# A change to a kernel

A Trainium2 kernel in Tile for eight cores. Each change is traced through the code before it is run; then its result is given, and at the end why.

## The kernel

This version passes the check below.

~~~python
import numpy as np
import ml_dtypes
import concourse.bass as bass
import concourse.replica_groups as rg
from concourse import mybir
from concourse.libnrt import PhysicalAddress
F32 = mybir.dt.float32
BF = mybir.dt.bfloat16
I32 = mybir.dt.int32
ENG = mybir.EngineType
ACTF = mybir.ActivationFunctionType
ALU = mybir.AluOpType
NE = 16
def input_shard_spec():
    return {"L0_attn_x": (("core_a", "core_b", "hbm"), None, None)}
def _consts():
    p = np.arange(128)
    tok = (2 * p[None] + np.arange(2)[:, None]).reshape(-1).astype(np.float32)
    ident = np.eye(128, dtype=np.float32)
    src = (p // 16) * 16 + (p % 16 + 8) % 16
    perm = np.zeros((128, 128), np.float32)
    perm[src, p] = 1.0
    c1 = np.concatenate([ident, perm], axis=1)
    inv = 1.0 / (10000.0 ** (np.arange(0, 16, 2, dtype=np.float32) / np.float32(16)))
    ang = inv[p % 8][:, None].astype(np.float32) * tok[None]
    sgn = np.where(p % 16 < 8, -1.0, 1.0)[:, None]
    mA = (p % 32 < 16).astype(np.float32)[:, None]
    c2 = np.concatenate([np.cos(ang), np.sin(ang) * sgn, mA, 1 - mA], axis=1)
    e2 = np.zeros((128, 128), np.float32)
    e2[2] = 1.0
    e3 = np.zeros((128, 128), np.float32)
    e3[3] = 1.0
    ones = np.zeros((128, 64), np.float32)
    ones[:, 0:16] = 1.0
    ones[:, 48:64] = 1.0
    tri = (p[:, None] < p[None, :]).astype(np.float32)
    iot = np.broadcast_to(np.repeat(np.arange(64, dtype=np.float32) - 128.0, NE)[None], (128, 64 * NE))
    c3 = np.concatenate([e2, e3, ones, tri, np.ones((128, 128), np.float32)], axis=1)
    return [c.astype(ml_dtypes.bfloat16) for c in (c1, c2, c3, iot)]
def _phys(arm, k=0):
    logical0 = arm.logical - arm.logical % 8
    return rg.logical_to_physical_core_id(logical0 + k, arm.node_id_4)
def kernel(tc, ins, outs):
    nc = tc.nc
    out = outs[0]
    V, A, G, T = nc.vector, nc.scalar, nc.gpsimd, nc.tensor
    cds = [nc.inline_tensor(c, name=f"cd{i}") for i, c in enumerate(_consts())]
    x = ins["L0_attn_x"]
    xr = x[:, :, :].flatten_outer_dims().rearrange("(b p n) d -> p b n d", p=128, n=2)
    with tc.sbuf_pool(name="w", bufs=1) as w, tc.sbuf_pool(name="s", bufs=2) as s, \
         tc.psum_pool(name="pO", bufs=1) as pO, tc.psum_pool(name="pm", bufs=3) as pm:
        every = w.tile([128, 8, 2, 2, 256], BF, name="every")
        xt = w.tile([128, 4, 256], BF, name="xt")
        c1 = w.tile([128, 256], BF, name="c1")
        c2 = w.tile([128, 514], BF, name="c2")
        c3 = w.tile([128, 576], BF, name="c3")
        c4 = w.tile([128, 64, NE], BF, name="c4")
        wn = w.tile([128, 4, 2, 256], BF, name="wn")
        R = w.tile([128, 256], BF, name="R")
        gn = w.tile([16, 256], BF, name="gn")
        guw = w.tile([128, 2, NE, 256], BF, name="guw")
        dnw = w.tile([128, NE, 256], BF, name="dnw")
        gh = w.tile([128, 2, 256], BF, name="gh")
        vp = w.tile([128, 4, 8, 2, 32], BF, name="vp")
        wrm = w.tile([128, 256], BF, name="wrm")
        nhalf = w.tile([128, 2], F32, name="nhalf")
        xT = w.tile([128, 2, 512], BF, name="xT")
        WT = w.tile([128, 2, 2, 2, 2, 128], BF, name="WT")
        WT2 = w.tile([128, 2, 2, 256], BF, name="WT2")
        mk = w.tile([128, 2], F32, name="mk")
        bT = w.tile([128, 2, 4], F32, name="bT")
        bTb = w.tile([128, 2, 4], BF, name="bTb")
        brot = w.tile([128, 2, 4], F32, name="brot")
        qks = [w.tile([128, 2, 2, 256], BF, name=f"qk{b}") for b in range(2)]
        qms = [w.tile([128, 2, 2, 256], BF, name=f"qm{b}") for b in range(2)]
        Ps = [[w.tile([128, 2, 4, 512], BF, name=f"P{b}{c}") for c in range(2)] for b in range(2)]
        aTs = [w.tile([128, 2, 256], BF, name=f"aT{b}") for b in range(2)]
        rds = w.tile([128, 2, 2, 256], F32, name="rds")
        GT = w.tile([128, 2, 32], BF, name="GT")
        GWT = w.tile([128, 2, 32], BF, name="GWT")
        x1b = w.tile([128, 4, 256], BF, name="x1b")
        OH = w.tile([128, 4, 64, NE], BF, name="OH")
        OHW = w.tile([128, 4, 64, NE], BF, name="OHW")
        cw = w.tile([128, 4, NE], BF, name="cw")
        msk = w.tile([128, 4, NE], BF, name="msk")
        rstds = w.tile([128, 4], F32, name="rstds")
        eps = 1e-5
        ident = c1[:, 0:128]
        perm = c1[:, 128:256]
        cos = c2[:, 0:256]
        sin = c2[:, 256:512]
        E2 = c3[:, 0:128]
        E3 = c3[:, 128:256]
        on = c3[:, 256:320]
        tri = c3[:, 320:448]
        ones = c3[:, 448:576]
        def bank(tag):
            if tag == "O":
                return pO.tile([128, 512], F32, name="O")
            return pm.tile([128, 512], F32, name="ps")
        def loads():
            V.memset(R[:], 0.0)
            V.memset(wrm[:], 0.0)
            V.memset(gh[:], 0.0)
            V.memset(vp[:], 0.0)
            V.memset(nhalf[:], -0.5)
            def wload(eng, i, nme):
                eng.dma_start(out=wn[:, i], in_=ins[f"L0_attn_{nme}_w"][:, :].rearrange("(c p) d -> p c d", p=128))
            def xload(eng, b):
                eng.dma_start(out=xt[:, 2 * b:2 * b + 2].rearrange("p n d -> p (n d)"), in_=xr[:, b].rearrange("p n d -> p (n d)"))
            S_ = nc.sync
            S_.dma_start(out=c1[:], in_=cds[0][:, :])
            xload(S_, 0)
            wload(S_, 1, "k")
            wload(S_, 0, "q")
            S_.dma_start(out=c2[:], in_=cds[1][:, :])
            G.dma_start(out=gn[:], in_=ins["L0_ffn_gate_w"][:, :])
            for i, nme in enumerate(("q", "k", "v", "out")):
                G.dma_start(out=R[i:i + 1, :], in_=ins[f"L0_attn_{nme}_b"][:].rearrange("(o d) -> o d", o=1))
            wload(S_, 2, "v")
            S_.dma_start(out=c3[:], in_=cds[2][:, :])
            xload(S_, 1)
            wload(S_, 3, "out")
            S_.dma_start(out=c4[:].rearrange("p s e -> p (s e)"), in_=cds[3][:, :])
            for hc in range(2):
                S_.dma_start(out=guw[:, hc], in_=ins["L0_ffn_gate_up_proj"][:, hc * 128:(hc + 1) * 128, :].rearrange("e p f -> p e f"))
            S_.dma_start(out=dnw[:], in_=ins["L0_ffn_down_proj"][:, :, :].rearrange("e p f -> p e f"))
        def warm():
            A.preload_act_table_set("natural_log_exp_and_others")
            fill(bank("O"), 15)
        def fill(ps, n):
            for _ in range(n):
                T.matmul(ps[:, 0:256], wrm[:, 0:128], wrm[:], start=True, stop=True)
        def xtrans(b, eng, tag):
            ps = bank(tag)
            for ic in range(2):
                for n in range(2):
                    T.matmul(ps[:, ic * 256 + n * 128:ic * 256 + (n + 1) * 128], xt[:, 2 * b + n, ic * 128:(ic + 1) * 128], ident, start=True, stop=True)
            eng(xT[:, :, b * 256:(b + 1) * 256], ps[:].rearrange("p (a t) -> p a t", a=2))
        def wtrans(c, e0, e1):
            ps = pS.tile([128, 2, 512], F32, name="S")
            for ic in range(2):
                for m in (1, 0):
                    T.matmul(ps[:, ic, m * 256:(m + 1) * 256], wn[:, m, c, ic * 128:(ic + 1) * 128], c1[:], start=True, stop=True)
            e0(WT[:, c, 0].rearrange("p m r o -> p (m r o)"), ps[:, 0])
            e1(WT[:, c, 1].rearrange("p m r o -> p (m r o)"), ps[:, 1])
        def biases():
            V.tensor_copy(mk[:], c2[:, 512:514])
            ps = bank("ps")
            for c in range(2):
                T.matmul(ps[:, c * 4:c * 4 + 4], R[:, c * 128:(c + 1) * 128], ident[:, 0:4], start=True, stop=True)
            V.tensor_copy(bTb[:].rearrange("p a b -> p (a b)"), ps[:, 0:8])
            V.tensor_copy(bT[:].rearrange("p a b -> p (a b)"), ps[:, 0:8])
            T.matmul(ps[:, 16:24], perm, bTb[:].rearrange("p a b -> p (a b)"), start=True, stop=True)
            V.tensor_copy(brot[:].rearrange("p a b -> p (a b)"), ps[:, 16:24])
        def qkmm(b, c):
            out_ = []
            for m in (1, 0):
                ps = bank("ps")
                for rot in range(2):
                    for ic in range(2):
                        T.matmul(ps[:, rot * 256:(rot + 1) * 256], WT[:, c, ic, m, rot], xT[:, ic, b * 256:(b + 1) * 256], start=ic == 0, stop=ic == 1)
                out_.append(ps)
            return out_
        def rope(b, c, pss, early=False):
            qk, qm = qks[b], qms[b]
            for m, ps in zip((1, 0), pss):
                t1 = s.tile([128, 256], BF, name="t1")
                t2 = s.tile([128, 256], BF, name="t2")
                if early and m == 0:
                    u1 = s.tile([128, 256], BF, name="u1")
                    u2 = s.tile([128, 256], BF, name="u2")
                    A.activation(u1[:], ps[:, 0:256], ACTF.Identity, bias=bT[:, c, m:m + 1])
                    A.activation(u2[:], ps[:, 256:512], ACTF.Identity, bias=brot[:, c, m:m + 1])
                    V.tensor_tensor(t1[:], u1[:], cos, op=ALU.mult)
                    V.tensor_tensor(t2[:], u2[:], sin, op=ALU.mult)
                else:
                    V.scalar_tensor_tensor(t1[:], ps[:, 0:256], bT[:, c, m:m + 1], cos, op0=ALU.add, op1=ALU.mult)
                    V.scalar_tensor_tensor(t2[:], ps[:, 256:512], brot[:, c, m:m + 1], sin, op0=ALU.add, op1=ALU.mult)
                V.tensor_tensor(qk[:, m, c], t1[:], t2[:], op=ALU.add)
            for h in range(2):
                V.tensor_scalar(qm[:, c, h], qk[:, 0, c], mk[:, h:h + 1], None, op0=ALU.mult)
        def score(b, c, k):
            kc, jj = k // 2, k % 2
            qk, qm, P = qks[b], qms[b], Ps[b][c]
            S = pS.tile([128, 2, 512], F32, name="S")
            for j2 in range(2):
                j = jj * 2 + j2
                T.matmul(S[:, j2], qk[32 * j:32 * j + 32, 1, c, kc * 128:(kc + 1) * 128],
                         qm[32 * j:32 * j + 32, c].rearrange("p a t -> p (a t)"), start=True, stop=True)
            A.activation(P[:, kc, 2 * jj:2 * jj + 2], S[:], ACTF.Exp, scale=0.25)
        def pv(b, c):
            P = Ps[b][c]
            ps = bank("O")
            for kind in range(2):
                for kc in range(2):
                    for h in range(2):
                        first = (kc == 0 and h == 0)
                        last = (kc == 1 and h == 1)
                        for j in range(4):
                            rhs = P[:, kc, j, h * 256:(h + 1) * 256]
                            lhsT = on[:, h * 32:h * 32 + 32] if kind == 0 else vp[:, 2 * b + kc, 4 * c + j, h]
                            T.matmul(ps[32 * j:32 * j + 32, kind * 256:kind * 256 + 256], lhsT, rhs, start=first, stop=last)
            return ps
        def norm_a(b, c, ps):
            A.activation(rds[:, b, c], ps[:, 0:256], ACTF.Ln)
            A.activation(rds[:, b, c], rds[:, b, c], ACTF.Exp, scale=-1.0)
        def norm_v(b, c, ps):
            V.tensor_tensor(aTs[b][:, c], ps[:, 256:512], rds[:, b, c], op=ALU.mult)
        def wtrans2(m, tag, eng):
            ps = bank(tag)
            for ic in range(2):
                for oc in range(2):
                    T.matmul(ps[:, ic * 256 + oc * 128:ic * 256 + (oc + 1) * 128], wn[:, 2 + m, oc, ic * 128:(ic + 1) * 128], ident, start=True, stop=True)
            eng(WT2[:, m].rearrange("p a o -> p (a o)"), ps[:])
        def vproj(b, tag):
            ps = bank(tag)
            for n2 in range(2):
                n = 2 * b + n2
                o = ps[:, n2 * 256:n2 * 256 + 256]
                for ic in range(2):
                    T.matmul(o, xT[:, ic, n * 128:(n + 1) * 128], WT2[:, 0, ic], start=ic == 0, stop=False)
                T.matmul(o, E2, R[:], start=False, stop=True)
            psv = ps[:].rearrange("p (n a s d) -> p n a s d", n=2, a=8, s=2)
            for h in range(2):
                V.tensor_copy(vp[:, 2 * b:2 * b + 2, :, h, h * 16:h * 16 + 16], psv[:, :, :, h, :])
        def router_w1():
            gm = w.tile([16, 1], F32, name="gm")
            gc = w.tile([16, 256], F32, name="gc")
            V.tensor_reduce(gm[:], gn[:], axis=mybir.AxisListType.X, op=ALU.add)
            V.tensor_scalar(gm[:], gm[:], -1.0 / 256, None, op0=ALU.mult)
            V.tensor_scalar(gc[:], gn[:], gm[:], None, op0=ALU.add)
            V.tensor_copy(gh[0:16, 0], gc[:])
            V.tensor_tensor(gh[0:16, 1], gc[:], gh[0:16, 0], op=ALU.subtract)
        def router_w2():
            ps = bank("ps")
            for ic in range(2):
                for hl in range(2):
                    T.matmul(ps[:, ic * 32 + hl * 16:ic * 32 + hl * 16 + 16], gh[:, hl, ic * 128:(ic + 1) * 128], ident[:, 0:16], start=True, stop=True)
            V.tensor_copy(GT[:].rearrange("p a b -> p (a b)"), ps[:, 0:64])
        def router_w3():
            ps = bank("ps")
            for c in range(2):
                for oc in range(2):
                    T.matmul(ps[:, c * 32:c * 32 + 32], wn[:, 3, oc, c * 128:(c + 1) * 128], GT[:, oc], start=oc == 0, stop=oc == 1)
            gwf = w.tile([128, 2, 16], F32, name="gwf")
            gwh = w.tile([128, 2, 32], F32, name="gwh")
            V.tensor_copy(gwh[:].rearrange("p a b -> p (a b)"), ps[:, 0:64])
            V.tensor_tensor(gwf[:], gwh[:, :, 0:16], gwh[:, :, 16:32], op=ALU.add)
            V.tensor_copy(GWT[:, :, 0:16], gwf[:])
            V.tensor_tensor(GWT[:, :, 16:32], gwf[:], GWT[:, :, 0:16], op=ALU.subtract)
        def rsqrt(y, var, k):
            ve = s.tile([128, k], F32, name=f"ve{k}")
            V.tensor_scalar(ve[:], var, eps, None, op0=ALU.add)
            G.tensor_tensor(y, ve[:], nhalf[:, 0:k], op=ALU.pow)
        def proj(b, nb):
            aT = aTs[b]
            n0 = 2 * b
            pp, pr = nb(), nb()
            for q in range(2):
                ts = slice(q * 128, q * 128 + 128)
                o = pp[:, q * 256:q * 256 + 256]
                T.matmul(o, ident, xt[:, n0 + q], start=True, stop=False)
                T.matmul(o, E3, R[:], start=False, stop=False)
                for c in range(2):
                    T.matmul(o, aT[:, c, ts], WT2[:, 1, c], start=False, stop=c == 1)
            for q in range(2):
                n = n0 + q
                ts = slice(q * 128, q * 128 + 128)
                o = pr[:, q * 32:q * 32 + 32]
                for ic in range(2):
                    T.matmul(o, xT[:, ic, n * 128:(n + 1) * 128], GT[:, ic], start=ic == 0, stop=False)
                    T.matmul(o, bTb[:, ic, 3:4].to_broadcast([128, 128]), GT[:, ic], start=False, stop=False)
                for c in range(2):
                    T.matmul(o, aT[:, c, ts], GWT[:, c], start=False, stop=c == 1)
            return pp, pr
        def ln_router(b, pp, pr, late):
            n0 = 2 * b
            st = s.tile([128, 2, 6], F32, name="st2")
            mv = s.tile([128, 2, 2], F32, name="mv2")
            lh = s.tile([128, 2, 16], F32, name="lh")
            L = s.tile([128, 2, 24], F32, name="L")
            th = s.tile([128, 2, 24], F32, name="th")
            dn = s.tile([128, 2], F32, name="dn")
            nm = s.tile([128, 2], F32, name="nm")
            cm = s.tile([128, 2, 16], F32, name="cm")
            posm = s.tile([128, 2, 16], BF, name="posm")
            rstd = rstds[:, n0:n0 + 2]
            prl = pr[:, 0:64].rearrange("p (q e) -> p q e", q=2)
            for q in range(2):
                V.bn_stats(st[:, q], pp[:, q * 256:q * 256 + 256])
            for q in range(2):
                V.bn_aggr(mv[:, q], st[:, q])
            rsqrt(rstd, mv[:, :, 1], 2)
            V.tensor_copy(lh[:], prl[:, :, 0:16])
            V.tensor_tensor(L[:, :, 0:16], lh[:], prl[:, :, 16:32], op=ALU.add)
            for q in range(2):
                V.max(L[:, q, 16:24], L[:, q, 0:16])
            V.tensor_tensor(msk[:, n0:n0 + 2], L[:, :, 0:16], L[:, :, 17:18].to_broadcast([128, 2, 16]), op=ALU.is_ge)
            po = pr[:, 256:288]
            T.matmul(po[:, 0:16], tri, msk[:, n0], start=True, stop=True)
            T.matmul(po[:, 16:32], ones, msk[:, n0], start=True, stop=False)
            T.matmul(po[:, 16:32], tri, msk[:, n0 + 1], start=False, stop=True)
            V.scalar_tensor_tensor(nm[:], mv[:, :, 0], -1.0, rstd, op0=ALU.mult, op1=ALU.mult)
            V.tensor_scalar(x1b[:, n0], pp[:, 0:256], mv[:, 0, 0:1], rstd[:, 0:1], op0=ALU.subtract, op1=ALU.mult)
            if late:
                A.activation(x1b[:, n0 + 1], pp[:, 256:512], ACTF.Identity, scale=rstd[:, 1:2], bias=nm[:, 1:2])
            else:
                V.tensor_scalar(x1b[:, n0 + 1], pp[:, 256:512], mv[:, 1, 0:1], rstd[:, 1:2], op0=ALU.subtract, op1=ALU.mult)
            V.scalar_tensor_tensor(posm[:], msk[:, n0:n0 + 2], -128.0, po.rearrange("p (q e) -> p q e", q=2), op0=ALU.mult, op1=ALU.add)
            for q in range(2):
                V.tensor_tensor(OH[:, n0 + q], c4[:], posm[:, q].rearrange("p (o e) -> p o e", o=1).to_broadcast([128, 64, 16]), op=ALU.is_equal)
            return L, th, dn, cm, rstd
        def combine_w(b, r, tanh):
            L, th, dn, cm, rstd = r
            n0 = 2 * b
            V.tensor_tensor(L[:], L[:], rstd.rearrange("p (q o) -> p q o", o=1).to_broadcast([128, 2, 24]), op=ALU.mult)
            if tanh:
                A.activation(th[:], L[:], ACTF.Tanh, scale=0.5)
                V.tensor_scalar(th[:], th[:], 1.0, None, op0=ALU.add)
            else:
                A.activation(th[:], L[:], ACTF.Exp, scale=-1.0)
                V.tensor_scalar(th[:], th[:], 1.0, None, op0=ALU.add)
                V.reciprocal(th[:, :, 0:18], th[:, :, 0:18])
            V.tensor_tensor(dn[:], th[:, :, 16], th[:, :, 17], op=ALU.add)
            V.tensor_tensor(cm[:], th[:, :, 0:16], msk[:, n0:n0 + 2], op=ALU.mult)
            V.reciprocal(dn[:], dn[:])
            V.tensor_tensor(cw[:, n0:n0 + 2], cm[:], dn[:].rearrange("p (q o) -> p q o", o=1).to_broadcast([128, 2, 16]), op=ALU.mult)
        def ohw(b, q):
            n = 2 * b + q
            G.tensor_tensor(OHW[:, n], OH[:, n], cw[:, n].rearrange("p (o e) -> p o e", o=1).to_broadcast([128, 64, 16]), op=ALU.mult)
        yss = [w.tile([128, 8, 256], BF, name=f"ys{b}") for b in range(2)]
        oTs = [w.tile([128, 8, 256], BF, name=f"oT{b}") for b in range(2)]
        def gather(b, g, nb):
            n0 = 2 * b
            xg = s.tile([128, 2, 512], BF, name="xg")
            for hc, k in ((0, V.tensor_copy), (1, A.copy)):
                ps = nb()
                for n in range(2):
                    T.matmul(ps[:], x1b[:, n0 + n, hc * 128:(hc + 1) * 128], OH[:, n0 + n, :, 8 * g:8 * g + 8].rearrange("p s e -> p e s"), start=n == 0, stop=n == 1)
                k(xg[:, hc], ps[:])
            return xg
        def gu(b, g, xg, nb):
            pg, pu = nb(), nb()
            for f, ps in ((0, pg), (1, pu)):
                for e in range(8):
                    for hc in range(2):
                        T.matmul(ps[:, e * 64:(e + 1) * 64], guw[:, hc, 8 * g + e, f * 128:(f + 1) * 128], xg[:, hc, e * 64:(e + 1) * 64], start=hc == 0, stop=hc == 1)
            return pg, pu
        def act(pgu):
            ea = s.tile([128, 512], BF, name="ea")
            it = s.tile([128, 512], BF, name="it")
            A.activation(ea[:], pgu[0][:], ACTF.Silu)
            V.tensor_tensor(it[:], ea[:], pgu[1][:], op=ALU.mult)
            return it
        def down(b, g, it, nb):
            for pr, kk in ((0, A.copy), (1, V.tensor_copy)):
                ps = nb()
                for k in range(2):
                    for h in range(2):
                        e = pr * 4 + k * 2 + h
                        T.matmul(ps[h * 64:h * 64 + 64, k * 256:k * 256 + 256], it[:, e * 64:(e + 1) * 64], dnw[:, 8 * g + e], start=True, stop=True)
                kk(yss[b][:, g * 4 + pr * 2:g * 4 + pr * 2 + 2].rearrange("p a d -> p (a d)"), ps[:])
        def ohT(b, g, nb, k):
            n0 = 2 * b
            pb = nb()[:].bitcast(BF)
            for pr in range(4):
                for q in range(2):
                    for h in range(2):
                        e = 8 * g + 2 * pr + h
                        T.transpose(pb[h * 64:h * 64 + 64, pr * 256 + q * 128:pr * 256 + (q + 1) * 128], OHW[:, n0 + q, :, e], ident)
            k(oTs[b][:, 4 * g:4 * g + 4].rearrange("p a d -> p (a d)"), pb)
        def comb(b, q, nb):
            n = 2 * b + q
            z = nb()
            T.matmul(z[:, 0:256], ident, x1b[:, n], start=True, stop=False)
            for pr in range(8):
                T.matmul(z[:, 0:256], oTs[b][:, pr, q * 128:(q + 1) * 128], yss[b][:, pr], start=False, stop=pr == 7)
            return z
        def ln2(b, q, z):
            st = s.tile([128, 6], F32, name="st")
            mv = s.tile([128, 2], F32, name="mv")
            rstd = s.tile([128, 1], F32, name="rstd")
            V.bn_stats(st[:], z[:, 0:256])
            V.bn_aggr(mv[:], st[:])
            rsqrt(rstd[:], mv[:, 1:2], 1)
            V.tensor_scalar(every[:, 0, b, q], z[:, 0:256], mv[:, 0:1], rstd[:], op0=ALU.subtract, op1=ALU.mult)
        def send(k, b, q0, q1):
            for arm in tc.SwitchCoreId([ENG.Pool], n=128):
                r = arm.logical % 8
                phys, me = _phys(arm), _phys(arm, r)
                pa = PhysicalAddress.from_phys(phys, node_id=arm.node_id_4)
                if r != 0:
                    cc.remote_dma(every[:, r, b, q0:q1], every[:, 0, b, q0:q1], remote_sem=sems[k], pid=pa.pnc, routing_id=pa.rid,
                                  dma_engine_mask=rg.get_dma_mask_from_physical(me, phys))
                else:
                    cc.wait_entry_barrier(synchronizes=[every[:]])
                    n = sum(bin(rg.get_dma_mask_from_physical(_phys(arm, i), phys)).count("1") for i in range(1, 8))
                    cc.wait_inc(sems[k], n, acquire=[every[:, 1:8, b, q0:q1]])
        loads()
        with tc.collective(replica_groups=[list(range(8))], shared_outs=[every[:]], sems=3) as cc, \
             tc.manual_schedule(engines={ENG.PE, ENG.Activation, ENG.DVE, ENG.Pool}):
            sems = cc.sems
            CV, CA = V.tensor_copy, A.copy
            pmb = lambda: bank("ps")
            with tc.psum_pool(name="pS", bufs=2) as pS:
                warm()
                xtrans(0, CA, "ps")
                router_w1()
                wtrans(0, CA, CV)
                biases()
                p = qkmm(0, 0)
                rope(0, 0, p, True)
                wtrans(1, CA, CA)
                p = qkmm(0, 1)
                score(0, 0, 0)
                score(0, 0, 1)
                rope(0, 1, p, True)
                wtrans2(0, "ps", CV)
                score(0, 0, 2)
                xtrans(1, CV, "ps")
                score(0, 0, 3)
                vproj(0, "ps")
                score(0, 1, 0)
                p = qkmm(1, 0)
                score(0, 1, 1)
                od = pv(0, 0)
                rope(1, 0, p)
                score(0, 1, 2)
                norm_a(0, 0, od)
                norm_v(0, 0, od)
                score(0, 1, 3)
                vproj(1, "ps")
                wtrans2(1, "ps", CV)
                score(1, 0, 0)
                p = qkmm(1, 1)
                score(1, 0, 1)
                od = pv(0, 1)
                rope(1, 1, p)
                score(1, 0, 2)
                norm_a(0, 1, od)
                norm_v(0, 1, od)
                score(1, 0, 3)
                router_w2()
                router_w3()
                score(1, 1, 0)
                pp, pr = proj(0, pmb)
                score(1, 1, 1)
                od = pv(1, 0)
                score(1, 1, 2)
                norm_a(1, 0, od)
                norm_v(1, 0, od)
                r0 = ln_router(0, pp, pr, False)
                score(1, 1, 3)
                combine_w(0, r0, False)
                ohw(0, 0)
            od = pv(1, 1)
            norm_a(1, 1, od)
            A.preload_act_table_set("silu_and_others")
            with tc.psum_pool(name="pN", bufs=4, reuse_waits="tile") as pN:
                pnb = lambda: pN.tile([128, 512], F32, name="pn")
                xg0 = gather(0, 0, pmb)
                norm_v(1, 1, od)
                pp, pr = proj(1, pnb)
                p0 = gu(0, 0, xg0, pmb)
                ohw(0, 1)
                xg1 = gather(0, 1, pnb)
                r1 = ln_router(1, pp, pr, True)
                i0 = act(p0)
                p1 = gu(0, 1, xg1, pnb)
                down(0, 0, i0, pmb)
                combine_w(1, r1, True)
                ohw(1, 0)
                i1 = act(p1)
                ohw(1, 1)
                xg2 = gather(1, 0, pnb)
                down(0, 1, i1, pmb)
                p2 = gu(1, 0, xg2, pnb)
                xg3 = gather(1, 1, pnb)
                ohT(0, 0, pmb, CV)
                ohT(0, 1, pmb, CA)
                i2 = act(p2)
                p3 = gu(1, 1, xg3, pnb)
                down(1, 0, i2, pmb)
                i3 = act(p3)
                z0 = comb(0, 0, pnb)
                z1 = comb(0, 1, pnb)
                ohT(1, 0, pmb, CV)
                down(1, 1, i3, pmb)
                ohT(1, 1, pnb, CA)
                ln2(0, 0, z0)
                ln2(0, 1, z1)
                z0 = comb(1, 0, pnb)
                z1 = comb(1, 1, pnb)
                ln2(1, 0, z0)
                ln2(1, 1, z1)
                send(0, 0, 0, 2)
                send(1, 1, 0, 1)
                send(2, 1, 1, 2)
            pid = nc.sync.partition_id()
            outr = out[:, :, :].flatten_outer_dims().rearrange("(r b p n) d -> p r b n d", p=128, b=2, n=2)
            with tc.If(pid == 0):
                nc.sync.dma_start(out=outr[:, :, 0].rearrange("p r n d -> p r (n d)"), in_=every[:, :, 0].rearrange("p r n d -> p r (n d)"))
                for n in range(2):
                    nc.sync.dma_start(out=outr[:, :, 1, n], in_=every[:, :, 1, n])
~~~

## The check

Each version is built for the chip and then run in the instruction-level simulator with its race detector on. The run must end, and the outputs must be finite and agree with the reference within bounds. A version can fail by a data race, a semaphore race, a deadlock, NaN or inf, wrong values, a read of memory that it has not written, or a refusal by the build. The simulator fills memory that was never written with NaN and refuses most reads of bytes that still belong to an earlier tile. Tile gives a tile its slot at its first write; tiles of one tag take their slots in the order in which the code first writes them, while other ready work may be reordered; a deadlock over slots is found when the kernel is built.

## Change 1, to the kernel above

~~~diff
--- before.py
+++ after.py
@@ -26,17 +26,17 @@
     sgn = np.where(p % 16 < 8, -1.0, 1.0)[:, None]
     mA = (p % 32 < 16).astype(np.float32)[:, None]
     c2 = np.concatenate([np.cos(ang), np.sin(ang) * sgn, mA, 1 - mA], axis=1)
-    e2 = np.zeros((128, 128), np.float32)
-    e2[2] = 1.0
-    e3 = np.zeros((128, 128), np.float32)
-    e3[3] = 1.0
+    rows = np.zeros((128, 4, 128), np.float32)
+    for r in range(4):
+        rows[r, r] = 1.0
     ones = np.zeros((128, 64), np.float32)
     ones[:, 0:16] = 1.0
     ones[:, 48:64] = 1.0
     tri = (p[:, None] < p[None, :]).astype(np.float32)
     iot = np.broadcast_to(np.repeat(np.arange(64, dtype=np.float32) - 128.0, NE)[None], (128, 64 * NE))
-    c3 = np.concatenate([e2, e3, ones, tri, np.ones((128, 128), np.float32)], axis=1)
-    return [c.astype(ml_dtypes.bfloat16) for c in (c1, c2, c3, iot)]
+    c3 = np.concatenate([ones, tri, np.ones((128, 128), np.float32)], axis=1)
+    c0 = np.concatenate([rows.reshape(128, 512)], axis=1)
+    return [c.astype(ml_dtypes.bfloat16) for c in (c1, c2, c3, iot, c0)]
 def _phys(arm, k=0):
     logical0 = arm.logical - arm.logical % 8
     return rg.logical_to_physical_core_id(logical0 + k, arm.node_id_4)
@@ -49,11 +49,12 @@
     xr = x[:, :, :].flatten_outer_dims().rearrange("(b p n) d -> p b n d", p=128, n=2)
     with tc.sbuf_pool(name="w", bufs=1) as w, tc.sbuf_pool(name="s", bufs=2) as s, \
          tc.psum_pool(name="pO", bufs=1) as pO, tc.psum_pool(name="pm", bufs=3) as pm:
-        every = w.tile([128, 8, 2, 2, 256], BF, name="every")
+        ev = [w.tile([128, 8, 2, 256], BF, name="ev0"), w.tile([128, 8, 256], BF, name="ev1"), w.tile([128, 8, 256], BF, name="ev2")]
         xt = w.tile([128, 4, 256], BF, name="xt")
         c1 = w.tile([128, 256], BF, name="c1")
+        c0 = w.tile([128, 4, 128], BF, name="c0")
         c2 = w.tile([128, 514], BF, name="c2")
-        c3 = w.tile([128, 576], BF, name="c3")
+        c3 = w.tile([128, 320], BF, name="c3")
         c4 = w.tile([128, 64, NE], BF, name="c4")
         wn = w.tile([128, 4, 2, 256], BF, name="wn")
         R = w.tile([128, 256], BF, name="R")
@@ -68,11 +69,10 @@
         WT = w.tile([128, 2, 2, 2, 2, 128], BF, name="WT")
         WT2 = w.tile([128, 2, 2, 256], BF, name="WT2")
         mk = w.tile([128, 2], F32, name="mk")
-        bT = w.tile([128, 2, 4], F32, name="bT")
         bTb = w.tile([128, 2, 4], BF, name="bTb")
-        brot = w.tile([128, 2, 4], F32, name="brot")
-        qks = [w.tile([128, 2, 2, 256], BF, name=f"qk{b}") for b in range(2)]
-        qms = [w.tile([128, 2, 2, 256], BF, name=f"qm{b}") for b in range(2)]
+        Rr = w.tile([128, 256], BF, name="Rr")
+        qks = [[w.tile([128, 2, 256], BF, name=f"qk{b}{c}") for c in range(2)] for b in range(2)]
+        qms = [[w.tile([128, 2, 256], BF, name=f"qm{b}{c}") for c in range(2)] for b in range(2)]
         Ps = [[w.tile([128, 2, 4, 512], BF, name=f"P{b}{c}") for c in range(2)] for b in range(2)]
         aTs = [w.tile([128, 2, 256], BF, name=f"aT{b}") for b in range(2)]
         rds = w.tile([128, 2, 2, 256], F32, name="rds")
@@ -89,15 +89,17 @@
         perm = c1[:, 128:256]
         cos = c2[:, 0:256]
         sin = c2[:, 256:512]
-        E2 = c3[:, 0:128]
-        E3 = c3[:, 128:256]
-        on = c3[:, 256:320]
-        tri = c3[:, 320:448]
-        ones = c3[:, 448:576]
+        on = c3[:, 0:64]
+        tri = c3[:, 64:192]
+        ones = c3[:, 192:320]
+        E = [c0[:, r] for r in range(4)]
+        def both(t):
+            return t.rearrange("p (o t) -> p o t", o=1).to_broadcast([128, 2, 256])
         def bank(tag):
             if tag == "O":
                 return pO.tile([128, 512], F32, name="O")
             return pm.tile([128, 512], F32, name="ps")
+        act_t = []
         def loads():
             V.memset(R[:], 0.0)
             V.memset(wrm[:], 0.0)
@@ -109,24 +111,29 @@
             def xload(eng, b):
                 eng.dma_start(out=xt[:, 2 * b:2 * b + 2].rearrange("p n d -> p (n d)"), in_=xr[:, b].rearrange("p n d -> p (n d)"))
             S_ = nc.sync
+            def bload(eng, i, nme):
+                eng.dma_start(out=R[i:i + 1, :], in_=ins[f"L0_attn_{nme}_b"][:].rearrange("(o d) -> o d", o=1))
             S_.dma_start(out=c1[:], in_=cds[0][:, :])
             xload(S_, 0)
             wload(S_, 1, "k")
             wload(S_, 0, "q")
+            bload(S_, 1, "k")
+            bload(S_, 0, "q")
+            S_.dma_start(out=c0[:].rearrange("p a b -> p (a b)"), in_=cds[4][:, :])
             S_.dma_start(out=c2[:], in_=cds[1][:, :])
             G.dma_start(out=gn[:], in_=ins["L0_ffn_gate_w"][:, :])
-            for i, nme in enumerate(("q", "k", "v", "out")):
-                G.dma_start(out=R[i:i + 1, :], in_=ins[f"L0_attn_{nme}_b"][:].rearrange("(o d) -> o d", o=1))
+            bload(G, 2, "v")
+            bload(G, 3, "out")
+            xload(S_, 1)
             wload(S_, 2, "v")
             S_.dma_start(out=c3[:], in_=cds[2][:, :])
-            xload(S_, 1)
             wload(S_, 3, "out")
             S_.dma_start(out=c4[:].rearrange("p s e -> p (s e)"), in_=cds[3][:, :])
             for hc in range(2):
                 S_.dma_start(out=guw[:, hc], in_=ins["L0_ffn_gate_up_proj"][:, hc * 128:(hc + 1) * 128, :].rearrange("e p f -> p e f"))
             S_.dma_start(out=dnw[:], in_=ins["L0_ffn_down_proj"][:, :, :].rearrange("e p f -> p e f"))
         def warm():
-            A.preload_act_table_set("natural_log_exp_and_others")
+            act_t.append(A.preload_act_table_set("natural_log_exp_and_others"))
             fill(bank("O"), 15)
         def fill(ps, n):
             for _ in range(n):
@@ -138,56 +145,58 @@
                     T.matmul(ps[:, ic * 256 + n * 128:ic * 256 + (n + 1) * 128], xt[:, 2 * b + n, ic * 128:(ic + 1) * 128], ident, start=True, stop=True)
             eng(xT[:, :, b * 256:(b + 1) * 256], ps[:].rearrange("p (a t) -> p a t", a=2))
         def wtrans(c, e0, e1):
-            ps = pS.tile([128, 2, 512], F32, name="S")
+            ps = sb()
             for ic in range(2):
                 for m in (1, 0):
-                    T.matmul(ps[:, ic, m * 256:(m + 1) * 256], wn[:, m, c, ic * 128:(ic + 1) * 128], c1[:], start=True, stop=True)
-            e0(WT[:, c, 0].rearrange("p m r o -> p (m r o)"), ps[:, 0])
-            e1(WT[:, c, 1].rearrange("p m r o -> p (m r o)"), ps[:, 1])
+                    T.matmul(ps[ic][:, m * 256:(m + 1) * 256], wn[:, m, c, ic * 128:(ic + 1) * 128], c1[:], start=True, stop=True)
+            e0(WT[:, c, 0].rearrange("p m r o -> p (m r o)"), ps[0])
+            e1(WT[:, c, 1].rearrange("p m r o -> p (m r o)"), ps[1])
+        def rswap():
+            rv = R[:].rearrange("p (h a d) -> p h a d", a=2, d=8)
+            rr = Rr[:].rearrange("p (h a d) -> p h a d", a=2, d=8)
+            for a in range(2):
+                V.tensor_copy(rr[:, :, a], rv[:, :, 1 - a])
         def biases():
             V.tensor_copy(mk[:], c2[:, 512:514])
             ps = bank("ps")
             for c in range(2):
                 T.matmul(ps[:, c * 4:c * 4 + 4], R[:, c * 128:(c + 1) * 128], ident[:, 0:4], start=True, stop=True)
             V.tensor_copy(bTb[:].rearrange("p a b -> p (a b)"), ps[:, 0:8])
-            V.tensor_copy(bT[:].rearrange("p a b -> p (a b)"), ps[:, 0:8])
-            T.matmul(ps[:, 16:24], perm, bTb[:].rearrange("p a b -> p (a b)"), start=True, stop=True)
-            V.tensor_copy(brot[:].rearrange("p a b -> p (a b)"), ps[:, 16:24])
-        def qkmm(b, c):
+        def qkmm(b, c, nb):
             out_ = []
-            for m in (1, 0):
-                ps = bank("ps")
-                for rot in range(2):
+            for rot in range(2):
+                ps = nb()
+                Rm = Rr if rot else R
+                for m in (1, 0):
+                    o = ps[:, m * 256:(m + 1) * 256]
                     for ic in range(2):
-                        T.matmul(ps[:, rot * 256:(rot + 1) * 256], WT[:, c, ic, m, rot], xT[:, ic, b * 256:(b + 1) * 256], start=ic == 0, stop=ic == 1)
+                        T.matmul(o, WT[:, c, ic, m, rot], xT[:, ic, b * 256:(b + 1) * 256], start=ic == 0, stop=False)
+                    T.matmul(o, Rm[:, c * 128:(c + 1) * 128], E[m].rearrange("p (o t) -> p o t", o=1).to_broadcast([128, 2, 128]), start=False, stop=True)
                 out_.append(ps)
             return out_
         def rope(b, c, pss, early=False):
-            qk, qm = qks[b], qms[b]
-            for m, ps in zip((1, 0), pss):
-                t1 = s.tile([128, 256], BF, name="t1")
-                t2 = s.tile([128, 256], BF, name="t2")
-                if early and m == 0:
-                    u1 = s.tile([128, 256], BF, name="u1")
-                    u2 = s.tile([128, 256], BF, name="u2")
-                    A.activation(u1[:], ps[:, 0:256], ACTF.Identity, bias=bT[:, c, m:m + 1])
-                    A.activation(u2[:], ps[:, 256:512], ACTF.Identity, bias=brot[:, c, m:m + 1])
-                    V.tensor_tensor(t1[:], u1[:], cos, op=ALU.mult)
-                    V.tensor_tensor(t2[:], u2[:], sin, op=ALU.mult)
-                else:
-                    V.scalar_tensor_tensor(t1[:], ps[:, 0:256], bT[:, c, m:m + 1], cos, op0=ALU.add, op1=ALU.mult)
-                    V.scalar_tensor_tensor(t2[:], ps[:, 256:512], brot[:, c, m:m + 1], sin, op0=ALU.add, op1=ALU.mult)
-                V.tensor_tensor(qk[:, m, c], t1[:], t2[:], op=ALU.add)
+            qk, qm = qks[b][c], qms[b][c]
+            t1 = s.tile([128, 2, 256], BF, name="t1")
+            t2 = s.tile([128, 2, 256], BF, name="t2")
+            pv_ = [p_[:].rearrange("p (m t) -> p m t", m=2) for p_ in pss]
+            V.tensor_tensor(t1[:], pv_[0], both(cos), op=ALU.mult)
+            if early:
+                u2 = s.tile([128, 2, 256], BF, name="u2")
+                A.copy(u2[:], pv_[1])
+                V.tensor_tensor(t2[:], u2[:], both(sin), op=ALU.mult)
+            else:
+                V.tensor_tensor(t2[:], pv_[1], both(sin), op=ALU.mult)
+            V.tensor_tensor(qk[:], t1[:], t2[:], op=ALU.add)
             for h in range(2):
-                V.tensor_scalar(qm[:, c, h], qk[:, 0, c], mk[:, h:h + 1], None, op0=ALU.mult)
+                V.tensor_scalar(qm[:, h], qk[:, 0], mk[:, h:h + 1], None, op0=ALU.mult)
         def score(b, c, k):
             kc, jj = k // 2, k % 2
-            qk, qm, P = qks[b], qms[b], Ps[b][c]
+            qk, qm, P = qks[b][c], qms[b][c], Ps[b][c]
             S = pS.tile([128, 2, 512], F32, name="S")
             for j2 in range(2):
                 j = jj * 2 + j2
-                T.matmul(S[:, j2], qk[32 * j:32 * j + 32, 1, c, kc * 128:(kc + 1) * 128],
-                         qm[32 * j:32 * j + 32, c].rearrange("p a t -> p (a t)"), start=True, stop=True)
+                T.matmul(S[:, j2], qk[32 * j:32 * j + 32, 1, kc * 128:(kc + 1) * 128],
+                         qm[32 * j:32 * j + 32].rearrange("p a t -> p (a t)"), start=True, stop=True)
             A.activation(P[:, kc, 2 * jj:2 * jj + 2], S[:], ACTF.Exp, scale=0.25)
         def pv(b, c):
             P = Ps[b][c]
@@ -204,7 +213,7 @@
             return ps
         def norm_a(b, c, ps):
             A.activation(rds[:, b, c], ps[:, 0:256], ACTF.Ln)
-            A.activation(rds[:, b, c], rds[:, b, c], ACTF.Exp, scale=-1.0)
+            return A.activation(rds[:, b, c], rds[:, b, c], ACTF.Exp, scale=-1.0)
         def norm_v(b, c, ps):
             V.tensor_tensor(aTs[b][:, c], ps[:, 256:512], rds[:, b, c], op=ALU.mult)
         def wtrans2(m, tag, eng):
@@ -220,7 +229,7 @@
                 o = ps[:, n2 * 256:n2 * 256 + 256]
                 for ic in range(2):
                     T.matmul(o, xT[:, ic, n * 128:(n + 1) * 128], WT2[:, 0, ic], start=ic == 0, stop=False)
-                T.matmul(o, E2, R[:], start=False, stop=True)
+                T.matmul(o, E[2], R[:], start=False, stop=True)
             psv = ps[:].rearrange("p (n a s d) -> p n a s d", n=2, a=8, s=2)
             for h in range(2):
                 V.tensor_copy(vp[:, 2 * b:2 * b + 2, :, h, h * 16:h * 16 + 16], psv[:, :, :, h, :])
@@ -261,7 +270,7 @@
                 ts = slice(q * 128, q * 128 + 128)
                 o = pp[:, q * 256:q * 256 + 256]
                 T.matmul(o, ident, xt[:, n0 + q], start=True, stop=False)
-                T.matmul(o, E3, R[:], start=False, stop=False)
+                T.matmul(o, E[3], R[:], start=False, stop=False)
                 for c in range(2):
                     T.matmul(o, aT[:, c, ts], WT2[:, 1, c], start=False, stop=c == 1)
             for q in range(2):
@@ -354,7 +363,7 @@
             V.tensor_tensor(it[:], ea[:], pgu[1][:], op=ALU.mult)
             return it
         def down(b, g, it, nb):
-            for pr, kk in ((0, A.copy), (1, V.tensor_copy)):
+            for pr, kk in ((0, A.copy), (1, A.copy if b else V.tensor_copy)):
                 ps = nb()
                 for k in range(2):
                     for h in range(2):
@@ -384,122 +393,133 @@
             V.bn_stats(st[:], z[:, 0:256])
             V.bn_aggr(mv[:], st[:])
             rsqrt(rstd[:], mv[:, 1:2], 1)
-            V.tensor_scalar(every[:, 0, b, q], z[:, 0:256], mv[:, 0:1], rstd[:], op0=ALU.subtract, op1=ALU.mult)
-        def send(k, b, q0, q1):
+            if q == 0:
+                V.tensor_scalar(piece(b, q, 0), z[:, 0:256], mv[:, 0:1], rstd[:], op0=ALU.subtract, op1=ALU.mult)
+            else:
+                nm = s.tile([128, 1], F32, name="nm1")
+                V.scalar_tensor_tensor(nm[:], mv[:, 0:1], -1.0, rstd[:], op0=ALU.mult, op1=ALU.mult)
+                A.activation(piece(b, q, 0), z[:, 0:256], ACTF.Identity, scale=rstd[:], bias=nm[:])
+        def piece(b, q, r):
+            return ev[0][:, r, q] if b == 0 else ev[1 + q][:, r]
+        def send(k):
             for arm in tc.SwitchCoreId([ENG.Pool], n=128):
                 r = arm.logical % 8
                 phys, me = _phys(arm), _phys(arm, r)
                 pa = PhysicalAddress.from_phys(phys, node_id=arm.node_id_4)
                 if r != 0:
-                    cc.remote_dma(every[:, r, b, q0:q1], every[:, 0, b, q0:q1], remote_sem=sems[k], pid=pa.pnc, routing_id=pa.rid,
+                    cc.remote_dma(ev[k][:, r], ev[k][:, 0], remote_sem=sems[k], pid=pa.pnc, routing_id=pa.rid,
                                   dma_engine_mask=rg.get_dma_mask_from_physical(me, phys))
                 else:
-                    cc.wait_entry_barrier(synchronizes=[every[:]])
+                    cc.wait_entry_barrier(synchronizes=[ev[k][:]])
                     n = sum(bin(rg.get_dma_mask_from_physical(_phys(arm, i), phys)).count("1") for i in range(1, 8))
-                    cc.wait_inc(sems[k], n, acquire=[every[:, 1:8, b, q0:q1]])
+                    cc.wait_inc(sems[k], n, acquire=[ev[k][:, 1:8]])
         loads()
-        with tc.collective(replica_groups=[list(range(8))], shared_outs=[every[:]], sems=3) as cc, \
-             tc.manual_schedule(engines={ENG.PE, ENG.Activation, ENG.DVE, ENG.Pool}):
+        with tc.collective(replica_groups=[list(range(8))], shared_outs=[t[:] for t in ev], sems=3) as cc:
             sems = cc.sems
             CV, CA = V.tensor_copy, A.copy
             pmb = lambda: bank("ps")
             with tc.psum_pool(name="pS", bufs=2) as pS:
+                def sb():
+                    t = pS.tile([128, 2, 512], F32, name="S")
+                    return [t[:, 0], t[:, 1]]
                 warm()
                 xtrans(0, CA, "ps")
-                router_w1()
                 wtrans(0, CA, CV)
-                biases()
-                p = qkmm(0, 0)
+                rswap()
+                p = qkmm(0, 0, pmb)
                 rope(0, 0, p, True)
                 wtrans(1, CA, CA)
-                p = qkmm(0, 1)
+                biases()
+                router_w1()
                 score(0, 0, 0)
                 score(0, 0, 1)
-                rope(0, 1, p, True)
+                p = qkmm(0, 1, pmb)
+                score(0, 0, 2)
+                score(0, 0, 3)
+                rope(0, 1, p, False)
+                score(0, 1, 0)
+                score(0, 1, 1)
+                xtrans(1, CA, "ps")
                 wtrans2(0, "ps", CV)
-                score(0, 0, 2)
-                xtrans(1, CV, "ps")
-                score(0, 0, 3)
                 vproj(0, "ps")
-                score(0, 1, 0)
-                p = qkmm(1, 0)
-                score(0, 1, 1)
                 od = pv(0, 0)
+                p = qkmm(1, 0, pmb)
+                score(0, 1, 2)
+                score(0, 1, 3)
                 rope(1, 0, p)
-                score(0, 1, 2)
                 norm_a(0, 0, od)
                 norm_v(0, 0, od)
-                score(0, 1, 3)
+                score(1, 0, 0)
+                score(1, 0, 1)
                 vproj(1, "ps")
-                wtrans2(1, "ps", CV)
-                score(1, 0, 0)
-                p = qkmm(1, 1)
-                score(1, 0, 1)
                 od = pv(0, 1)
+                p = qkmm(1, 1, pmb)
+                score(1, 0, 2)
+                score(1, 0, 3)
                 rope(1, 1, p)
-                score(1, 0, 2)
                 norm_a(0, 1, od)
                 norm_v(0, 1, od)
-                score(1, 0, 3)
+                score(1, 1, 0)
+                score(1, 1, 1)
+                wtrans2(1, "ps", CV)
                 router_w2()
                 router_w3()
-                score(1, 1, 0)
-                pp, pr = proj(0, pmb)
-                score(1, 1, 1)
                 od = pv(1, 0)
                 score(1, 1, 2)
+                score(1, 1, 3)
                 norm_a(1, 0, od)
                 norm_v(1, 0, od)
+                pp, pr = proj(0, pmb)
                 r0 = ln_router(0, pp, pr, False)
-                score(1, 1, 3)
                 combine_w(0, r0, False)
-                ohw(0, 0)
             od = pv(1, 1)
-            norm_a(1, 1, od)
-            A.preload_act_table_set("silu_and_others")
-            with tc.psum_pool(name="pN", bufs=4, reuse_waits="tile") as pN:
+            last = norm_a(1, 1, od)
+            norm_v(1, 1, od)
+            with tc.issue_after(last.ins):
+                pl = A.preload_act_table_set("silu_and_others")
+            with tc.psum_pool(name="pN", bufs=4, reuse_waits="tile") as pN, tc.issue_after(pl.ins):
                 pnb = lambda: pN.tile([128, 512], F32, name="pn")
                 xg0 = gather(0, 0, pmb)
-                norm_v(1, 1, od)
+                p0 = gu(0, 0, xg0, pmb)
+                ohw(0, 0)
                 pp, pr = proj(1, pnb)
-                p0 = gu(0, 0, xg0, pmb)
+                r1 = ln_router(1, pp, pr, True)
                 ohw(0, 1)
-                xg1 = gather(0, 1, pnb)
-                r1 = ln_router(1, pp, pr, True)
                 i0 = act(p0)
-                p1 = gu(0, 1, xg1, pnb)
-                down(0, 0, i0, pmb)
+                xg1 = gather(0, 1, pmb)
+                p1 = gu(0, 1, xg1, pmb)
+                xg2 = gather(1, 0, pnb)
+                p2 = gu(1, 0, xg2, pnb)
                 combine_w(1, r1, True)
                 ohw(1, 0)
+                ohw(1, 1)
+                down(0, 0, i0, pmb)
+                i2 = act(p2)
+                xg3 = gather(1, 1, pnb)
+                p3 = gu(1, 1, xg3, pnb)
                 i1 = act(p1)
-                ohw(1, 1)
-                xg2 = gather(1, 0, pnb)
                 down(0, 1, i1, pmb)
-                p2 = gu(1, 0, xg2, pnb)
-                xg3 = gather(1, 1, pnb)
                 ohT(0, 0, pmb, CV)
                 ohT(0, 1, pmb, CA)
-                i2 = act(p2)
-                p3 = gu(1, 1, xg3, pnb)
-                down(1, 0, i2, pmb)
-                i3 = act(p3)
-                z0 = comb(0, 0, pnb)
-                z1 = comb(0, 1, pnb)
-                ohT(1, 0, pmb, CV)
-                down(1, 1, i3, pmb)
-                ohT(1, 1, pnb, CA)
+                down(1, 0, i2, pnb)
+                z0 = comb(0, 0, pmb)
+                z1 = comb(0, 1, pmb)
                 ln2(0, 0, z0)
                 ln2(0, 1, z1)
+                send(0)
+                i3 = act(p3)
+                ohT(1, 0, pnb, CV)
+                ohT(1, 1, pnb, CA)
+                down(1, 1, i3, pnb)
                 z0 = comb(1, 0, pnb)
                 z1 = comb(1, 1, pnb)
                 ln2(1, 0, z0)
                 ln2(1, 1, z1)
-                send(0, 0, 0, 2)
-                send(1, 1, 0, 1)
-                send(2, 1, 1, 2)
+                send(1)
+                send(2)
             pid = nc.sync.partition_id()
             outr = out[:, :, :].flatten_outer_dims().rearrange("(r b p n) d -> p r b n d", p=128, b=2, n=2)
             with tc.If(pid == 0):
-                nc.sync.dma_start(out=outr[:, :, 0].rearrange("p r n d -> p r (n d)"), in_=every[:, :, 0].rearrange("p r n d -> p r (n d)"))
+                nc.sync.dma_start(out=outr[:, :, 0].rearrange("p r n d -> p r (n d)"), in_=ev[0][:].rearrange("p r n d -> p r (n d)"))
                 for n in range(2):
-                    nc.sync.dma_start(out=outr[:, :, 1, n], in_=every[:, :, 1, n])
+                    nc.sync.dma_start(out=outr[:, :, 1, n], in_=ev[1 + n][:])
~~~

### Trace

1. The diff, in its order.
 - `_consts`: `e2`/`e3` become `rows` (128,4,128), sent as a fifth constant `c0`; `c3` shrinks to 320 columns.
 - `every` splits into `ev[0]` [128,8,2,256] and `ev[1]`, `ev[2]` [128,8,256].
 - `bT` and `brot` go, `Rr` comes; `qks`/`qms` are split per c.
 - `E`, `both` and `act_t` are added, and `on`, `tri`, `ones` get new offsets.
 - `loads`: the q and k bias loads move from `G` to `S_`, and `c0` is loaded.
 - `wtrans` takes `sb()`; `rswap` is new; `biases` loses its rotated part but keeps the `mk` copy.
 - `qkmm` adds bias through a matmul; `rope` works on both m at once; `score` has new indices.
 - `norm_a` returns its instruction; `down`, `ln2` and `send` change, and `piece` is new.
 - `manual_schedule` is removed, the main sequence is reordered, and `issue_after` is used twice.

2. Constants. `rows[r, r] = 1.0` sets row r of block r to ones, so `E[r] = c0[:, r]` is a 128x128 matrix with ones on partition r. `E[2]` and `E[3]` equal the old `E2` and `E3`. The slices of `c3` are 0:64, 64:192 and 192:320, in the order of `np.concatenate([ones, tri, np.ones(...)])`. The list returns `c0` at index 4, and the load uses `cds[4]`, 512 columns into 4x128. This closes.

3. Bias through `qkmm`. Does `T.matmul(o, Rm[:, c * 128:(c + 1) * 128], E[m]...)` add the right row? The contraction over partitions gives R[m, c*128+o] at every token, and `bload(S_, 1, "k")`, `bload(S_, 0, "q")` put q in row 0 and k in row 1, matching `wn` index m. The moving operand is [128,2,128] with step 0, 256 columns, equal to the width of `o`. The flags are start for ic 0, neither for ic 1, stop on the bias. The m=1 group ends before m=0 starts in the same bank; the Trainium skill's PSUM page says a first matmul clears bits and not data, so the finished m=1 half survives.

4. Rotated bias. `perm` has src = (p//16)*16 + (p%16+8)%16, a swap of the 8-wide halves of each 16. `rswap` views R as 16 heads x 2 x 8 and writes `rr[:, :, a]` from `rv[:, :, 1 - a]`, the same swap. All of `Rr` is written, by a=0 and a=1, before `qkmm(0, 0, pmb)`. R itself is memset and rows 0..3 are loaded in `loads`. This closes.

5. The bias loads on `S_` need no cast if the bias dtype is that of the weights, which `wload(S_, ...)` already puts into BF tiles; the printed lines do not give the dtype. Not a basis for a finding.

6. `rope` reads. `t1` takes `pv_[0]`, one PSUM input, with `cos` in SBUF; the early path copies `pv_[1]` to `u2` on ScalarE; the sum goes to `qk`. The last lines are:
 `V.tensor_scalar(qm[:, h], qk[:, 0], mk[:, h:h + 1], None, op0=ALU.mult)`.
 Who writes `mk` before the first such read? The only writer is in `biases`: `V.tensor_copy(mk[:], c2[:, 512:514])`.

7. The main sequence in the new order is:
 `rswap()`, `p = qkmm(0, 0, pmb)`, `rope(0, 0, p, True)`, `wtrans(1, CA, CA)`, `biases()`.
 In the old order `biases()` stood before `p = qkmm(0, 0)` and so before the first `rope`. Now `rope(0, 0, ...)` is traced with `mk` as pointer scalar for h=0 and h=1 before any instruction writes `mk`. `loads` does not write it: its memsets are R, wrm, gh, vp and nhalf. No DMA names it.

8. Could the scheduler move the copy ahead of the read? Dependencies follow code order: the read stands first, so the later copy is a write after a read and must stay behind it. Removing `manual_schedule` does not turn it into a producer. Further, `mk` gets its slot only at its first write, which comes after this read, so the read has no written bytes under that name. The bytes are never written on any schedule. Had the simulator let it through, `qm` would be NaN and reach `score(0, 0, 0)`; the unwritten read comes before that.

9. `bTb`, the other product of `biases`, is read only in `proj`, after it. `bT` and `brot` have no remaining reader. `router_w1` moved later, but outside it `gh` is read only by `router_w2`, far after. These close.

10. PSUM slots. Under `pS` the banks are 1 (O), 3 (ps) and 2x2 (S), eight in all; later `pN` takes 4 in place of `pS`. Each `qkmm` holds two ps slots until its `rope` reads. In the last phase `p1` holds two of three ps slots while `down(0, 0, i0, pmb)` uses the third, one tile at a time. In `pN`, `p3` holds two while `down(1, 0, i2, pnb)` passes through the others, and `act(p3)` frees them before `comb(1, ...)`. No slot cycle appears.

11. `s` slots: `it` goes i0, i2, i1, i3; i1 can take the slot of i0, freed by `down(0, 0, ...)`, and i3 that of i1 or i2, freed by `down(0, 1, ...)` and `down(1, 0, ...)`, each earlier in the code. `issue_after(last.ins)` and `issue_after(pl.ins)` hold ScalarE work behind `norm_a(1, 1, od)`, which needs only the O bank. No cycle.

12. `send(k)`: peers put `ev[k][:, 0]` into `ev[k][:, r]` and core 0 waits on its own `sems[k]`. Peers do not wait for later work of core 0, so the mid-stream wait after `ln2(0, 1, z1)` can be met. `piece` writes slot 0 for each (b, q), and shapes match the output DMAs, [128,8,512] and [128,8,256].

13. Weighing. The `mk` read in `rope(0, 0, p, True)` precedes its only write, on every schedule and every core, early in the kernel. Nothing else found fails. The expected first failure is a read of memory never written; a NaN result or a refusal at build is a less likely naming of the same fault.

Verdict before the run: it reads memory that it has not written, or goes out of bounds (chance of passing: 3 in 100).

### Result

The version read memory that it had not written, or went out of bounds.

~~~text
concourse.bass_interp.WorkerFailure: Worker process crashed during simulation: 1 (exit code 1), 2 (exit code 1), 3 (exit code 1), 4 (exit code 1), 5 (exit code 1), 6 (exit code 1), 7 (exit code 1), 8 (exit code 1)
Worker 1 raised RuntimeError: Attempt to read data for sbuf tensor mk_127 (id: 27) accessed memory that's uninitialized
(The other workers' errors are in this exception's `raised`, and on stderr.)
~~~

## Trying a fix

Steps 6 to 8 found this. The message's `mk_127` is their `mk`, which `rope(0, 0, p, True)` reads before `biases()` writes it. The repair moves only the `mk` copy into `rswap`, ahead of that `rope`, and leaves `biases()` at its new, later place.

~~~diff
--- before.py
+++ after.py
@@ -157,6 +157,6 @@
             for a in range(2):
                 V.tensor_copy(rr[:, :, a], rv[:, :, 1 - a])
+            V.tensor_copy(mk[:], c2[:, 512:514])
         def biases():
-            V.tensor_copy(mk[:], c2[:, 512:514])
             ps = bank("ps")
             for c in range(2):
~~~

`rswap()` now writes both columns of `mk` before any `rope`, so each mask read depends on a written tile. The copy needs only `c2`, which that `rope` already needs, and it adds no tile or PSUM slot. The failing version built, so slot trouble is unlikely. What remains is a fault hidden behind the early stop, such as a race in the three sends or a wrong value once `manual_schedule` is gone. Chance of passing: 77 in 100.

The patched version passed the check.

The run confirms that a producer ahead of the first `rope` is enough, and that no second fault lay behind the early stop in the simulator; the patched version was not run on a chip. The patch cures the fault. `biases()` keeps its later place, so no part of the change is given up. Placing the copy directly before the first `rope` would also do. The patch is one hunk, and its added line was not tested without the removal in `biases()`.

## Why change 1 failed

The message and the order of the calls decide it. Tile takes dependencies from program order, so a copy traced after the read is ordered after it and cannot feed it. In the passing kernel `biases()` stood before `p = qkmm(0, 0)` and so protected the read.

A chip would be harmed too (not run): by the code's order the first `rope` multiplies q by whatever bytes lay in that slot, so `qms[0][0]` and the scores made from it are garbage.

The trace in hindsight. Steps 6 and 7 decided it, and step 8 rightly ruled out a scheduler that moves the copy ahead.

Step 12 speaks of "the mid-stream wait after `ln2(0, 1, z1)`", which is false. By default `cc.wait_inc` executes nothing and holds no engine; core 0's later reads and writes of `ev[k][:, 1:8]` wait, here the output DMAs. Its conclusion that nothing hangs stands.

Step 5 rests on a bias dtype that is not printed. The failing version was built, which already ruled out the slot deadlocks of steps 10 and 11 and a cast in the bias loads of step 5; its run stopped too early to settle step 12. The patched version keeps the lines of steps 5, 10, 11 and 12, so its run settles those for the simulator.

To carry over. When a change moves the call of a setup helper, list every tile that the helper writes and check that each read that needs the written value, inside other helpers too, still comes after the new place of the call.
